# A change to a kernel

A Trainium2 kernel in raw Bass. Each change is traced through the code before it is run; then its result is given, and at the end why.

## The inputs

From the reference program:

~~~python
kernel_name = 'mk_adj_seq_d1_adj_r2_9c2efb'
~~~

The reference program's inputs, by name, type and shape:

~~~text
x: float32 [128, 64, 128]
adj: float32 [128, 64, 64]
L0_gnn_We1: float32 [256, 128]
L0_gnn_be1: float32 [128]
L0_gnn_ge: float32 [128]
L0_gnn_bge: float32 [128]
L0_gnn_We2: float32 [128, 128]
L0_gnn_be2: float32 [128]
L0_gnn_Wn1: float32 [256, 128]
L0_gnn_bn1: float32 [128]
L0_gnn_gn: float32 [128]
L0_gnn_bgn: float32 [128]
L0_gnn_Wn2: float32 [128, 128]
L0_gnn_bn2: float32 [128]
~~~

## The kernel

This version passes the check below. Parts that the changes do not touch are left out, as marked.

~~~python
from contextlib import ExitStack
import numpy as np
import concourse.bass as bass
from concourse import mybir
F32 = mybir.dt.float32
F32R = mybir.dt.float32r
I32 = mybir.dt.int32
ALU = mybir.AluOpType
ACT = mybir.ActivationFunctionType
AXX = mybir.AxisListType.X
B, N, D = 128, 64, 128
PAIRS = B // 2
QUADS = PAIRS // 2
EPS = 1e-5
UNITS = 16
TILES = 8
K_B, K_A, K_S = 0, 64, 96
K_ROWS = 114
SLOT = 32
GS = 132
RUNS = ((0, 3), (3, 6), (6, 8), (8, 11), (11, 14), (14, 16))
RUN_LAG = 1
U_RING = 3
Z_RING = 8
X_RING = 4
NEWTON_C = (0.5 ** (1 / 3), 1.0, 2.0)
R_SCALE = 16.0
RSQRT_MAGIC = 0x5F3759DF - 2 ** 23 / 3
XT, XA, XB, XN, XW = 0, 128, 256, 384, 512
XCOLS = 576
W_A, W_B, BE1_R, GE_R, BGE_R, BE1_C = 0, 128, 256, 384, 512, 640
W1_COLS = 641
WN_A, WN_B, WE2T, BE2_BC, BN1_R, BN2_R, WN2, GN_C, BGN_C = 0, 128, 256, 384, 512, 640, 768, 896, 897
W2_COLS = 898
C_ID, C_MASK, C_ONES, C_ROWS = 0, 128, 384, 512
CONST_COLS = 528
class Quad:
    def __init__(self, c):
        self.c = c
    def __add__(self, d):
        return Quad(self.c + d)
    def __sub__(self, d):
        return Quad(self.c - d)
    def exists(self):
        return 0 <= self.c < QUADS
    def ring(self, n):
        return self.c % n
    def count(self, each=1):
        return (self.c + 1) * each
    def slot_count(self, n, each=16):
        return (self.c // n + 1) * each
    def unit(self, u):
        return self.c * UNITS + u
    def unit_count(self, u):
        return self.unit(u) + 1
    def run_count(self, r):
        return self.c * len(RUNS) + r + 1
def schedule(iteration):
    for c in range(QUADS + 2):
        iteration(Quad(c))
def build(nc, xw, w1_in, w2_in, const_in, select_in, out):
    ctx = ExitStack()
    with ctx:
        def sb(name, shape, dt=F32):
            return ctx.enter_context(nc.sbuf_tensor(name, shape, dt))
        def pb(name, shape):
            return ctx.enter_context(nc.psum_tensor(name, shape, F32))
        def sem(name):
            return ctx.enter_context(nc.semaphore(name))
        def dram(name, shape):
            return nc.dram_tensor(name, shape, F32, kind="Internal").ap()
# ... lines 72 to 75 left out
        w2 = sb("w2", [128, W2_COLS])
        const = sb("const", [128, CONST_COLS])
        select = sb("select", [128, 16 * N])
        ident = const[:, C_ID:C_ID + 128]
# ... lines 80 to 82 left out
        rowmask = const[:, C_ROWS:C_ROWS + 16].rearrange("q (m t) -> q m t", m=4)
        be1_r, ge_r, bge_r = (w1[:, o:o + D] for o in (BE1_R, GE_R, BGE_R))
        bn1_r, bn2_r = (w2[:, o:o + D] for o in (BN1_R, BN2_R))
        wn1 = w2[:, WN_A:WN_A + 2 * D].rearrange("q (m f) -> q m f", m=2)
        mean = sb("mean", [128, 6])
        w1c = sb("w1c", [128, 2, D])
        w_ab = sb("w_ab", [128, 2, D])
        w_h = sb("w_h", [128, D])
        be1c_col = sb("be1c_col", [128, 1])
        be1c_r = sb("be1c_r", [128, D])
        bge_s = sb("bge_s", [128, D])
        bias_hl = sb("bias_hl", [128, 4, D], F32R)
        gconst = sb("gconst", [128, 4, D])
# ... lines 96 to 98 left out
        eps = sb("eps", [128, 2])
        minus_half = sb("minus_half", [128, 2])
        newton_c = sb("newton_c", [128, 3])
        warm = sb("warm", [128, 2])
        xin = sb("xin", [128, X_RING, 2, XCOLS])
        ab = sb("ab", [128, 2, 2, D])
        ab_hl = sb("ab_hl", [128, 2, 2, 2, D], F32R)
        abT = sb("abT", [128, 2, 256])
        sq = sb("sq", [128, 2, 256])
        ve = sb("ve", [128, 2, N])
        y = sb("y", [128, 2, N])
        nt = sb("nt", [128, 2, 2, N])
        std = sb("std", [128, 2, N])
# ... lines 112 to 138 left out
        w1_loaded, w2_loaded = sem("w1_loaded"), sem("w2_loaded")
        const_loaded, select_loaded = sem("const_loaded"), sem("select_loaded")
        x_in = [sem(f"x_in{n}") for n in range(X_RING)]
# ... lines 142 to 146 left out
        centred, gmov_const, lsta_const = sem("centred"), sem("gmov_const"), sem("lsta_const")
        gconst_done = sem("gconst_done")
        fold_in, fold_full, fold_done = sem("fold_in"), sem("fold_full"), sem("fold_done")
        pool_const, ones_done = sem("pool_const"), sem("ones_done")
        abT_full, abT_done, sq_done = sem("abT_full"), sem("abT_done"), sem("sq_done")
        ab_full, ab_done, hi_done, lo_done = sem("ab_full"), sem("ab_done"), sem("hi_done"), sem("lo_done")
        v_full, ve_done, y_done = sem("v_full"), sem("ve_done"), sem("y_done")
        r_done, std_done, s_hi_done, s_done = sem("r_done"), sem("std_done"), sem("s_hi_done"), sem("s_done")
        rT_full, rT_done = sem("rT_full"), sem("rT_done")
        wsel_done, xb_done, vb_done = sem("wsel_done"), sem("xb_done"), sem("vb_done")
        u_full, z_done, g_done, sum_done = sem("u_full"), sem("z_done"), sem("g_done"), sem("sum_done")
        ms_done = [sem(f"ms_done{n}") for n in range(2)]
        mT_full, mT_done = sem("mT_full"), sem("mT_done")
        h_full, h_read, stats_done, mv_done = sem("h_full"), sem("h_read"), sem("stats_done"), sem("mv_done")
        rstd_done, n1_done, n1T_full, g2_done = sem("rstd_done"), sem("n1_done"), sem("n1T_full"), sem("g2_done")
        y_full, out_done = sem("y_full"), sem("out_done")
# ... lines 163 to 167 left out
        def _(sp):
            def load_x(k):
                if k.c >= X_RING:
                    sp.wait_ge(h_full, (k - X_RING).count())
                    sp.wait_ge(xb_done, (k - X_RING).count())
                sp.dma_start(xin[:, k.ring(X_RING)].rearrange("q a c -> q (a c)"), xw[k.c]).then_inc(x_in[k.ring(X_RING)], 16)
            def store_products(k):
                sp.wait_ge(lo_done, k.count())
                sp.dma_start(store_ab[k.c].rearrange("a m l q f -> q (a m l) f"),
                             ab_hl[:].bitcast(F32).rearrange("q a m l f -> q (a m l) f")).then_inc(ab_stored, 16)
            def load_g(k, pair):
                if k.c >= 1:
                    sp.wait_ge(z_done, (k - 1).unit_count(8 * pair + 7))
                if pair == 0:
                    sp.wait_ge(ab_stored, k.count(16))
                gv = gmov[pair][:].bitcast(F32)
                src = store_ab[k.c][pair, 1].rearrange("l (jl ph) f -> (l jl) ph f", ph=4)
                sp.dma_start(gv[K_B:K_A].rearrange("q ph (t f) -> q ph t f", t=4),
                             src.unsqueeze(2).to_broadcast([64, 4, 4, D])).then_inc(g_in[pair], 16)
                src = store_ab[k.c][pair, 0].rearrange("l (r p) f -> (l r) (p f)", p=8)
                sp.dma_start(gv[K_A:K_S].rearrange("q (h par) x -> q h (par x)", h=2),
                             src.unsqueeze(1).to_broadcast([32, 2, 8 * D])).then_inc(g_in[pair], 16)
            def store_std(k):
                sp.wait_ge(s_done, k.count())
                sp.dma_start(store_s[k.c].rearrange("a c q j -> q (a c) j"),
                             s_hl[:].bitcast(F32).rearrange("q a c j -> q (a c) j")).then_inc(s_stored, 16)
            def load_s(k, pair):
                if pair == 0:
                    sp.wait_ge(s_stored, k.count(16))
                lv = lsta[pair][:].bitcast(F32)
                sv = store_s[k.c][pair].rearrange("c (par i) j -> c par (i j)", par=2)
                for par in range(2):
                    sp.dma_start(lv[K_S:K_S + 16, par],
                                 sv[:, par].rearrange("c (tl x) -> c tl x", tl=4)).then_inc(l_in[pair], 16)
            def store_rT(k):
                sp.wait_ge(rT_done, k.count())
                sp.dma_start(store_r[k.c].rearrange("p q e -> q p e"), rT[:]).then_inc(r_stored, 16)
            def load_r(k):
                sp.wait_ge(r_stored, k.count(16))
                sp.dma_start(rwa[k.ring(2)][:].rearrange("q s e -> q (s e)"),
                             store_r[k.c].rearrange("p (jl s) e -> (p jl) (s e)", s=4)).then_inc(r_in[k.ring(2)], 16)
            def store_out(k):
                sp.wait_ge(out_done, k.count())
                sp.dma_start(out_v[k.c], outs[:, k.ring(2)]).then_inc(out_stored[k.ring(2)], 16)
            sp.dma_start(w1[:], w1_in).then_inc(w1_loaded, 16)
            load_x(Quad(0))
            sp.dma_start(const[:], const_in).then_inc(const_loaded, 16)
            sp.dma_start(select[:], select_in).then_inc(select_loaded, 16)
            load_x(Quad(1))
            sp.dma_start(w2[:], w2_in).then_inc(w2_loaded, 16)
            store_products(Quad(0))
            load_g(Quad(0), 0)
# ... lines 220 to 226 left out
            def iteration(k):
                if k.exists():
                    load_g(k, 1)
                    load_s(k, 1)
                if (k - 2).exists():
                    store_out(k - 2)
                if (k + 1).exists():
                    store_std(k + 1)
                    store_rT(k + 1)
                    load_r(k + 1)
                    load_g(k + 1, 0)
                    load_s(k + 1, 0)
                if (k + 3).exists():
                    load_x(k + 3)
                if (k + 2).exists():
                    store_products(k + 2)
            schedule(iteration)
            for n in range(2):
                sp.wait_ge(out_stored[n], QUADS // 2 * 16)
        @block.gpsimd
        def _(pool):
            def squares(k):
                pool.wait_ge(abT_done, k.count())
                if (k - 1).exists():
                    pool.wait_ge(v_full, (k - 1).count())
                nc.gpsimd.tensor_tensor(sq[:], abT[:], abT[:], ALU.mult).then_inc(sq_done, 1)
            def split(k):
                pool.wait_ge(ab_done, k.count())
                if (k - 1).exists():
                    pool.wait_ge(ab_stored, (k - 1).count(16))
                nc.gpsimd.tensor_copy(ab_hl[:, :, :, 0], ab[:]).then_inc(hi_done, 1)
                pool.wait_ge(hi_done, k.count())
                nc.gpsimd.tensor_tensor(ab_hl[:, :, :, 1], ab[:], ab_hl[:, :, :, 0].bitcast(F32),
                                        ALU.subtract).then_inc(lo_done, 1)
            def newton(k):
                pool.wait_ge(y_done, k.count())
                done = 0
                def step(ins):
                    nonlocal done
                    done += 1
                    ins.then_inc(newton_step, 1)
                    pool.wait_ge(newton_step, (k - 2).count(11) + done)
                for n in range(3):
                    step(nc.gpsimd.tensor_tensor(nt[:, 0], y[:], y[:], ALU.mult))
                    step(nc.gpsimd.tensor_tensor(nt[:, 1], nt[:, 0], ve[:], ALU.mult))
                    step(nc.gpsimd.tensor_tensor(nt[:, 0], newton_c[:, n:n + 1].unsqueeze(2).to_broadcast([128, 2, N]), nt[:, 1],
                                                 ALU.subtract))
                    if n < 2:
                        step(nc.gpsimd.tensor_tensor(y[:], y[:], nt[:, 0], ALU.mult))
                pool.wait_ge(rT_full, (k - 1).count())
                nc.gpsimd.tensor_tensor(r[:].rearrange("q jl a h -> q a jl h"),
                                        y[:].rearrange("q a (jl h) -> q a jl h", h=2),
                                        nt[:, 0].rearrange("q a (jl h) -> q a jl h", h=2), ALU.mult).then_inc(r_done, 1)
            def deviations(k):
                pool.wait_ge(r_done, k.count())
                if (k - 1).exists():
                    pool.wait_ge(s_stored, (k - 1).count(16))
                v = ve[:].rearrange("q a (jl h) -> q a jl h", h=2)
                rv = r[:].rearrange("q jl a h -> q a jl h")
# ... lines 286 to 301 left out
            def node_bias(k):
                pool.wait_ge(ms_done[1], k.count())
                if (k - 1).exists():
                    pool.wait_ge(h_read, (k - 1).count())
                nc.gpsimd.tensor_tensor(vb[:], v_r[:].unsqueeze(1).to_broadcast([128, 2, D]),
                                        ms[:, :, D:D + 1].to_broadcast([128, 2, D]), ALU.mult).then_inc(pool_vb, 1)
                pool.wait_ge(pool_vb, k.count())
                nc.gpsimd.tensor_tensor(vb[:], vb[:], bn1_r.unsqueeze(1).to_broadcast([128, 2, D]),
                                        ALU.add).then_inc(vb_done, 1)
            def residual(k):
                if (k - 2).exists():
                    pool.wait_ge(out_done, (k - 2).count())
                nc.gpsimd.tensor_tensor(xb[:, k.ring(2)], xin[:, k.ring(X_RING), :, XN:XN + D],
                                        bn2_r.unsqueeze(1).to_broadcast([128, 2, D]), ALU.add).then_inc(xb_done, 1)
            def normalise(k):
                pool.wait_ge(mv_done, k.count())
                nc.gpsimd.tensor_tensor(vpe[:], mv[:, :, 1], eps[:], ALU.add).then_inc(pool_rstd, 1)
                pool.wait_ge(pool_rstd, k.count())
                nc.gpsimd.tensor_tensor(rstd[:], vpe[:], minus_half[:], ALU.pow).then_inc(rstd_done, 1)
                pool.wait_ge(rstd_done, k.count())
                if (k - 1).exists():
                    pool.wait_ge(n1T_full, (k - 1).count())
                nc.gpsimd.tensor_tensor(n1[:], hpre[:], rstd[:].unsqueeze(2).to_broadcast([128, 2, D]),
                                        ALU.mult).then_inc(n1_done, 1)
            nc.gpsimd.memset(wsel[0][:], 0.0).then_inc(pool_const, 1)
            nc.gpsimd.memset(eps[:], EPS).then_inc(pool_const, 1)
            nc.gpsimd.memset(minus_half[:], -0.5).then_inc(pool_const, 1)
            for n, c in enumerate(NEWTON_C):
                nc.gpsimd.memset(newton_c[:, n:n + 1], 3 * c * c).then_inc(pool_const, 1)
            nc.gpsimd.memset(g[:, :, :, D:D + 1], 1.0).then_inc(ones_done, 1)
            squares(Quad(0))
            pool.wait_ge(pool_const, 6)
            pool.wait_ge(const_loaded, 16)
            split(Quad(0))
            squares(Quad(1))
            select_weights(Quad(0))
            deviations(Quad(0))
            split(Quad(1))
            nc.gpsimd.memset(wsel[1][:], 0.0).then_inc(pool_const, 1)
            pool.wait_ge(pool_const, 7)
            pool.wait_ge(w2_loaded, 16)
            def iteration(k):
                if (k + 1).exists():
                    newton(k + 1)
                    deviations(k + 1)
                    select_weights(k + 1)
                if (k - 1).exists():
                    if k.c == 1:
                        pool.wait_ge(fold_done, 1)
                    node_bias(k - 1)
                if (k + 2).exists():
                    squares(k + 2)
                if (k - 1).exists():
                    residual(k - 1)
                    normalise(k - 1)
                if (k + 2).exists():
                    split(k + 2)
            schedule(iteration)
        @block.scalar
        def _(act):
            def copy_abT(k):
                act.wait_ge(abT_full, k.count())
                if (k - 1).exists():
                    act.wait_ge(v_full, (k - 1).count())
                    act.wait_ge(sq_done, (k - 1).count())
                nc.scalar.activation(abT[:, 0], p[:, 0:256], ACT.Identity, bias=be1c_col[:])
                nc.scalar.copy(abT[:, 1], p[:, 256:512]).then_inc(abT_done, 1)
            def copy_ab(k, src):
                act.wait_ge(ab_full, k.count())
                if (k - 1).exists():
                    act.wait_ge(lo_done, (k - 1).count())
                nc.scalar.copy(ab[:].rearrange("q a m f -> q (a m f)"), src).then_inc(ab_done, 1)
            def copy_rT(k):
                act.wait_ge(rT_full, k.count())
                if (k - 1).exists():
                    act.wait_ge(r_stored, (k - 1).count(16))
                src = (p[:, 256:384] if k.c else first_r).rearrange("q (pt tq p) -> q p tq pt", pt=8, tq=4)
                nc.scalar.copy(rT[:].rearrange("q p (tq pt) -> q p tq pt", tq=4), src).then_inc(rT_done, 1)
            def copy_messages(k, pair):
                act.wait_ge(sum_done, k.run_count(3 * pair + 2))
                if (k - 1).exists():
                    act.wait_ge(mT_full, (k - 1).count())
                    act.wait_ge(vb_done, (k - 1).count())
                nc.scalar.copy(ms[:, pair, 0:D + 1], msg[:, 0:D + 1]).then_inc(ms_done[pair], 1)
            def copy_mT(k):
                act.wait_ge(mT_full, k.count())
                if (k - 1).exists():
                    act.wait_ge(h_full, (k - 1).count())
                nc.scalar.copy(mT[:].rearrange("q a f -> q (a f)"), p[:, 0:256]).then_inc(mT_done, 1)
            def node_gelu(k):
                act.wait_ge(n1T_full, k.count())
                if (k - 1).exists():
                    act.wait_ge(y_full, (k - 1).count())
                nc.scalar.activation(g2T[:].rearrange("q a f -> q (a f)"), p[:, 0:256], ACT.Gelu,
                                     bias=w2[:, BGN_C:BGN_C + 1], scale=w2[:, GN_C:GN_C + 1]).then_inc(g2_done, 1)
            def edge_gelu(k, u):
                act.wait_ge(z_done, k.unit_count(u))
                slot = u % Z_RING
                nc.scalar.activation(g[:, slot, :, 0:D], z[:, slot], ACT.Gelu).then_inc(g_done, 1)
            def lsta_constants(n):
                nc.scalar.copy(lsta[n][:], select[:].unsqueeze(1).to_broadcast([128, 2, 16 * N])).then_inc(lsta_const, 1)
            def gmov_constants(n):
                nc.scalar.copy(gmov[n][K_S:128], gconst[K_S:128].rearrange("q t f -> q (t f)").unsqueeze(1)
                               .to_broadcast([32, 4, 4 * D])).then_inc(gmov_const, 1)
            act.wait_ge(pool_const, 6)
            nc.scalar.activation(warm[:], eps[:], ACT.Gelu)
            act.wait_ge(select_loaded, 16)
            lsta_constants(0)
            act.wait_ge(centred, 1)
            copy_abT(Quad(0))
            copy_ab(Quad(0), first_ab[0])
# ... lines 413 to 415 left out
            copy_rT(Quad(0))
            act.wait_ge(gconst_done, 1)
            for n in range(2):
                gmov_constants(n)
            act.wait_ge(w2_loaded, 16)
            def iteration(k):
                for u in range(UNITS):
                    if k.exists():
                        if u == 0 and k.c == 0:
                            act.wait_ge(ones_done, 1)
                        edge_gelu(k, u)
                    if u == 1 and (k - 1).exists():
                        copy_messages(k - 1, 1)
                    if u == 3 and (k + 2).exists():
                        copy_abT(k + 2)
                    if u == 5:
                        if (k + 1).exists():
                            act.wait_ge(rT_full, (k + 1).count())
                        if (k - 1).exists():
                            copy_mT(k - 1)
                        if (k + 1).exists():
                            copy_rT(k + 1)
                    if u == 10 and k.exists():
                        copy_messages(k, 0)
                    if u == 11 and (k + 2).exists():
                        copy_ab(k + 2, p[:])
                    if u == 13 and (k - 1).exists():
                        node_gelu(k - 1)
            schedule(iteration)
        @block.vector
        def _(dve):
            steps = [0]
            def link(ins):
                steps[0] += 1
                ins.then_inc(dve_step, 1)
                dve.wait_ge(dve_step, steps[0])
            def variance(k):
                dve.wait_ge(v_full, k.count())
                if (k - 1).exists():
                    dve.wait_ge(s_done, (k - 1).count())
                nc.vector.tensor_scalar(ve[:].rearrange("q a j -> q (a j)"), p[:, 256:256 + 2 * N] if k.c else first_v, 0.0, EPS,
                                        ALU.max, ALU.add).then_inc(ve_done, 1)
            def first_guess(k):
                dve.wait_ge(ve_done, k.count())
                nc.vector.tensor_scalar(y[:].bitcast(I32), ve[:].bitcast(I32), -0.5, float(RSQRT_MAGIC), ALU.mult,
                                        ALU.add).then_inc(y_done, 1)
            def first_newton():
                dve.wait_ge(y_done, 1)
                for n, c in enumerate(NEWTON_C):
                    link(nc.vector.scalar_tensor_tensor(out=nt[:, 0], in0=y[:], scalar=-1.0, in1=y[:],
                                                        op0=ALU.mult, op1=ALU.mult))
                    link(nc.vector.tensor_tensor(nt[:, 1], nt[:, 0], ve[:], ALU.mult))
                    if n < 2:
                        link(nc.vector.scalar_tensor_tensor(out=y[:], in0=nt[:, 1], scalar=3 * c * c, in1=y[:],
                                                            op0=ALU.add, op1=ALU.mult))
                    else:
                        for a in range(2):
                            last = nc.vector.scalar_tensor_tensor(
                                out=r[:, :, a],
                                in0=nt[:, 1, a].rearrange("q (jl h) -> q jl h", h=2), scalar=3 * c * c,
                                in1=y[:, a].rearrange("q (jl h) -> q jl h", h=2), op0=ALU.add, op1=ALU.mult)
                        last.then_inc(r_done, 1)
            def node_sum(k):
                dve.wait_ge(h_full, k.count())
                dve.wait_ge(vb_done, k.count())
                if (k - 1).exists():
                    dve.wait_ge(n1_done, (k - 1).count())
                nc.vector.tensor_tensor(hpre[:].rearrange("q a f -> q (a f)"), p[:, 0:256],
                                        vb[:].rearrange("q a f -> q (a f)"), ALU.add).then_inc(h_read, 1)
            def node_stats(k):
                dve.wait_ge(h_read, k.count())
                nc.vector.bn_stats(stats[:, 0], hpre[:, 0])
                nc.vector.bn_stats(stats[:, 1], hpre[:, 1]).then_inc(stats_done, 1)
            def node_mean(k):
                nc.vector.bn_aggr(mv[:, 0], stats[:, 0])
                nc.vector.bn_aggr(mv[:, 1], stats[:, 1]).then_inc(mv_done, 1)
            def finish(k):
                dve.wait_ge(y_full, k.count())
                dve.wait_ge(xb_done, k.count())
                if (k - 2).exists():
                    dve.wait_ge(out_stored[k.ring(2)], (k - 2).slot_count(2))
                nc.vector.tensor_tensor(outs[:, k.ring(2)].rearrange("q a f -> q (a f)"), p[:, 0:256],
                                        xb[:, k.ring(2)].rearrange("q a f -> q (a f)"), ALU.add).then_inc(out_done, 1)
            def scale(k, u):
                dve.wait_ge(u_full, k.unit_count(u))
                if u == 0:
                    dve.wait_ge(r_in[k.ring(2)], k.slot_count(2))
                s, tq = divmod(u, 4)
                rv = rwa[k.ring(2)][:, s, TILES * tq:TILES * (tq + 1)]
                nc.vector.tensor_tensor(z[:, u % Z_RING], up[k.unit(u) % U_RING][:],
                                        rv.unsqueeze(2).to_broadcast([128, TILES, D]), ALU.mult).then_inc(z_done, 1)
            dve.wait_ge(w1_loaded, 16)
            w1v = w1[:, W_A:W_A + 2 * D].rearrange("q (m f) -> q m f", m=2)
            nc.vector.reduce_sum(mean[:, 0:2], w1v, axis=AXX)
            link(nc.vector.reduce_sum(mean[:, 2:3], be1_r, axis=AXX))
            link(nc.vector.tensor_scalar(mean[:, 0:3], mean[:, 0:3], 1.0 / D, None, ALU.mult))
            nc.vector.tensor_scalar(be1c_col[:], w1[:, BE1_C:BE1_C + 1], mean[:, 2:3], None, ALU.subtract)
            nc.vector.tensor_scalar(w1c[:, 0], w1v[:, 0], mean[:, 0:1], None, ALU.subtract)
            link(nc.vector.tensor_scalar(w1c[:, 1], w1v[:, 1], mean[:, 1:2], 1.0 / 64, ALU.subtract, ALU.mult))
            nc.vector.scalar_tensor_tensor(out=w_ab[:, 0], in0=w1c[:, 0], scalar=1 / R_SCALE, in1=ge_r,
                                           op0=ALU.mult, op1=ALU.mult)
            nc.vector.scalar_tensor_tensor(out=w_ab[:, 1], in0=w1c[:, 1], scalar=64 / R_SCALE, in1=ge_r,
                                           op0=ALU.mult, op1=ALU.mult).then_inc(centred, 1)
            nc.vector.tensor_scalar(bge_s[:], bge_r, 1 / R_SCALE ** 2, None, ALU.mult)
            link(nc.vector.tensor_scalar(be1c_r[:], be1_r, mean[:, 2:3], None, ALU.subtract))
            link(nc.vector.scalar_tensor_tensor(out=be1c_r[:], in0=be1c_r[:], scalar=1 / R_SCALE, in1=ge_r,
                                                op0=ALU.mult, op1=ALU.mult))
            sources = ((0, bge_s[:]), (2, be1c_r[:]))
            for m, src in sources:
# ... lines 525 to 528 left out
            link(last)
            dve.wait_ge(const_loaded, 16)
            q = slice(K_S, 128)
            bias = [bias_hl[q, m].bitcast(F32) for m in range(4)]
# ... lines 533 to 539 left out
            for tl in range(4):
                last = nc.vector.scalar_tensor_tensor(out=gconst[q, tl], in0=bias[1], scalar=rowmask[q, 1, tl:tl + 1],
                                                      in1=gconst[q, tl], op0=ALU.mult, op1=ALU.add)
            last.then_inc(gconst_done, 1)
            variance(Quad(0))
            first_guess(Quad(0))
            first_newton()
            variance(Quad(1))
            first_guess(Quad(1))
            dve.wait_ge(w2_loaded, 16)
            nc.vector.reduce_sum(mean[:, 3:5], wn1, axis=AXX)
            link(nc.vector.reduce_sum(mean[:, 5:6], bn1_r, axis=AXX))
            link(nc.vector.tensor_scalar(mean[:, 3:6], mean[:, 3:6], 1.0 / D, None, ALU.mult))
            nc.vector.tensor_scalar(w_h[:], wn1[:, 0], mean[:, 3:4], None, ALU.subtract)
            nc.vector.tensor_scalar(bn1_r, bn1_r, mean[:, 5:6], None, ALU.subtract)
            nc.vector.tensor_scalar(wn1[:, 1], wn1[:, 1], mean[:, 4:5], None, ALU.subtract).then_inc(fold_in, 1)
            def iteration(k):
                for u in range(UNITS):
                    if k.exists():
                        scale(k, u)
                    if u == 0 and k.c == 0:
                        dve.wait_ge(fold_full, 1)
                        nc.vector.tensor_copy(wc[:], p[:, 0:D])
                        nc.vector.tensor_copy(v_r[:], p[:, D:2 * D]).then_inc(fold_done, 1)
                    if u == 2 and (k - 2).exists():
                        finish(k - 2)
                    if u == 10:
                        if (k + 2).exists():
                            dve.wait_ge(v_full, (k + 2).count())
                        if (k - 1).exists():
                            node_sum(k - 1)
                        if (k + 2).exists():
                            variance(k + 2)
                    if u == 11:
                        if (k - 1).exists():
                            node_stats(k - 1)
                        if (k + 2).exists():
                            first_guess(k + 2)
                        if (k - 1).exists():
                            dve.wait_ge(stats_done, (k - 1).count())
                            node_mean(k - 1)
            schedule(iteration)
        @block.tensor
        def _(pe):
            def feature_products(k):
                pe.wait_ge(x_in[k.ring(X_RING)], k.slot_count(X_RING))
                xT = xin[:, k.ring(X_RING), :, XT:XT + 128]
                nc.tensor.matmul(p[:, 0:256], w1c[:, 0], xT, start=True, stop=True)
                nc.tensor.matmul(p[:, 256:512], w1c[:, 1], xT, start=True, stop=True).then_inc(abT_full, 1)
            def node_products(k, dst):
                for a in range(2):
                    nc.tensor.matmul(dst[:, 256 * a:256 * a + D], xin[:, k.ring(X_RING), a, XA:XA + 128], w_ab[:, 0],
                                     start=True, stop=True)
                    last = nc.tensor.matmul(dst[:, 256 * a + D:256 * a + 2 * D], xin[:, k.ring(X_RING), a, XB:XB + 128],
                                            w_ab[:, 1], start=True, stop=True)
                last.then_inc(ab_full, 1)
            def variances(k, dst):
                pe.wait_ge(sq_done, k.count())
                for a in range(2):
                    for t in range(3):
                        for par in range(2):
                            s = slice(128 * a + 64 * par, 128 * a + 64 * par + 64)
                            left, right = ((abT[:, 0, s], abT[:, 1, s]), (sq[:, 0, s], ones_a), (ones_b, sq[:, 1, s]))[t]
                            last = nc.tensor.matmul(dst[64 * par:64 * par + 64, N * a:N * a + N], left, right,
                                                    start=(t == 0), stop=(t == 2))
                last.then_inc(v_full, 1)
            def transpose_r(k, dst):
                pe.wait_ge(r_done, k.count())
                nc.tensor.transpose(dst, r[:].rearrange("q jl a h -> q (jl a h)"), ident).then_inc(rT_full, 1)
            def u_product(k, u):
                pair = u // 8
                if u % 8 == 0:
                    pe.wait_ge(g_in[pair], k.count(32))
                    pe.wait_ge(l_in[pair], k.count(32))
                n = k.unit(u)
                if n >= U_RING:
                    pe.wait_ge(z_done, k.unit_count(u - U_RING))
                h, tq = divmod(u % 8, 4)
                for par in range(2):
                    selector = lsta[pair][0:K_ROWS, par, 256 * tq:256 * tq + 256].rearrange("q (e h) -> q h e", h=2)
                    last = nc.tensor.matmul(up[n % U_RING][:, 4 * par:4 * par + 4, :].rearrange("q t f -> q (t f)"),
                                            selector[:, h], gmov[pair][0:K_ROWS, 2 * h + par, :],
                                            start=True, stop=True)
                last.then_inc(u_full, 1)
# ... lines 624 to 642 left out
            def transpose_messages(k):
                for a in range(2):
                    pe.wait_ge(ms_done[a], k.count())
                for a in range(2):
                    last = nc.tensor.transpose(p[:, 128 * a:128 * a + 128], ms[:, a, 0:D], ident)
                last.then_inc(mT_full, 1)
            def node_hidden(k):
                pe.wait_ge(mT_done, k.count())
                for a in range(2):
                    o = p[:, 128 * a:128 * a + 128]
                    nc.tensor.matmul(o, mT[:, a], wc[:], start=True, stop=False)
                    last = nc.tensor.matmul(o, xin[:, k.ring(X_RING), a, XT:XT + 128], w_h[:], start=False, stop=True)
                last.then_inc(h_full, 1)
            def transpose_n1(k):
                pe.wait_ge(n1_done, k.count())
                for a in range(2):
                    last = nc.tensor.transpose(p[:, 128 * a:128 * a + 128], n1[:, a], ident)
                last.then_inc(n1T_full, 1)
            def node_output(k):
                pe.wait_ge(g2_done, k.count())
                for a in range(2):
                    last = nc.tensor.matmul(p[:, 128 * a:128 * a + 128], g2T[:, a], w2[:, WN2:WN2 + D],
                                            start=True, stop=True)
                last.then_inc(y_full, 1)
            pe.wait_ge(centred, 1)
            feature_products(Quad(0))
            node_products(Quad(0), first_ab[0])
            pe.wait_ge(abT_done, 1)
            feature_products(Quad(1))
            pe.wait_ge(const_loaded, 16)
            variances(Quad(0), first_v)
            node_products(Quad(1), first_ab[1])
            transpose_r(Quad(0), first_r)
            pe.wait_ge(abT_done, 2)
            variances(Quad(1), p[:, 256:384])
            pe.wait_ge(gmov_const, 2)
            def iteration(k):
                nxt, two, prev, old = (k + 1).exists(), (k + 2).exists(), k - 1, k - 2
                for run, (first, end) in enumerate(RUNS):
                    for u in range(first, end):
                        if k.exists():
                            if k.unit(u) == 1:
                                pe.wait_ge(ab_done, 2)
                            if k.unit(u) == 2:
                                pe.wait_ge(rT_done, 1)
                            u_product(k, u)
                    if run == 0 and k.c == 0:
                        pe.wait_ge(w2_loaded, 16)
                        pe.wait_ge(fold_in, 1)
                        pe.wait_ge(ve_done, 2)
                        nc.tensor.matmul(p[:, 0:D], w2[:, WE2T:WE2T + D], wn1[:, 1], start=True, stop=True)
                        nc.tensor.matmul(p[:, D:2 * D], w2[:, BE2_BC:BE2_BC + D], wn1[:, 1], start=True,
                                         stop=True).then_inc(fold_full, 1)
                    if run == 0 and old.exists():
                        node_output(old)
                    if run == 1 and two:
                        if old.exists():
                            pe.wait_ge(out_done, old.count())
                        elif k.c == 0:
                            pe.wait_ge(fold_done, 1)
                        else:
                            pe.wait_ge(ab_done, (k + 1).count())
                        feature_products(k + 2)
                    if run == 2:
                        if two:
                            pe.wait_ge(abT_done, (k + 2).count())
                        elif old.exists():
                            pe.wait_ge(out_done, old.count())
                        if prev.exists():
                            transpose_messages(prev)
                        if nxt:
                            transpose_r(k + 1, p[:, 256:384])
                    if run == 3:
                        if prev.exists():
                            pe.wait_ge(mT_done, prev.count())
                        if nxt:
                            pe.wait_ge(rT_done, (k + 1).count())
                        if prev.exists():
                            node_hidden(prev)
                        if two:
                            variances(k + 2, p[:, 256:384])
                    if run == 4 and two:
                        if prev.exists():
                            pe.wait_ge(h_read, prev.count())
                        pe.wait_ge(ve_done, (k + 2).count())
                        node_products(k + 2, p)
                    if run == 5 and prev.exists():
                        if two:
                            pe.wait_ge(ab_done, (k + 2).count())
                        transpose_n1(prev)
                    of, run_of = (k, run - RUN_LAG) if run >= RUN_LAG else (prev, run - RUN_LAG + len(RUNS))
                    if of.exists():
                        weighted_sum(of, run_of)
            schedule(iteration)
_WEIGHTS = ['We1', 'be1', 'ge', 'bge', 'We2', 'be2', 'Wn1', 'bn1', 'gn', 'bgn', 'Wn2', 'bn2']
# ... lines 738 to 740 left out
    p, jl = np.divmod(np.arange(128), 32)
# ... lines 742 to 760 left out
def kernel(x, adj, **weights):
# ... lines 762 to 771 left out
    def rows(v):
        return np.broadcast_to(v[None, :], (128, D))
    def col(v):
        return v[:, None]
    w1 = np.concatenate([w["We1"][:D], w["We1"][D:], rows(w["be1"]), rows(w["ge"]), rows(w["bge"]), col(w["be1"])], axis=1)
    w2 = np.concatenate([w["Wn1"][:D], w["Wn1"][D:], w["We2"].T, np.broadcast_to(col(w["be2"]), (128, D)), rows(w["bn1"]),
                         rows(w["bn2"]), w["Wn2"], col(w["gn"]), col(w["bgn"])], axis=1)
# ... lines 779 to 782 left out
    for name, a in given.items():
        a = np.ascontiguousarray(a)
        arrays[f"in_{name}"] = a
        args.append(nc.dram_tensor(f"in_{name}", a.shape, mybir.dt.from_np(a.dtype), kind="ExternalInput").ap())
    args.append(nc.dram_tensor("out_x", (B, N, D), F32, kind="ExternalOutput").ap())
# ... lines 788 to 791 left out
~~~

## The check

Each version is built for the chip and then run in the instruction-level simulator with its race detector on. The run must end, and the outputs must be finite and agree with the reference within bounds. A version can fail by a data race, a semaphore race, a deadlock, NaN or inf, wrong values, a read of memory that it has not written, or a refusal by the build. The simulator fills memory that was never written with NaN and refuses most reads of bytes that still belong to an earlier tile.

## Change 1, to the kernel above

~~~diff
--- before.py
+++ after.py
@@ -86,7 +86,7 @@
         wn1 = w2[:, WN_A:WN_A + 2 * D].rearrange("q (m f) -> q m f", m=2)
         mean = sb("mean", [128, 6])
         w1c = sb("w1c", [128, 2, D])
-        w_ab = sb("w_ab", [128, 2, D])
+        ge_s = sb("ge_s", [128, 2, D])
         w_h = sb("w_h", [128, D])
         be1c_col = sb("be1c_col", [128, 1])
         be1c_r = sb("be1c_r", [128, D])
@@ -102,6 +102,7 @@
         warm = sb("warm", [128, 2])
         xin = sb("xin", [128, X_RING, 2, XCOLS])
         ab = sb("ab", [128, 2, 2, D])
+        ab_s = sb("ab_s", [128, 2, 2, D])
         ab_hl = sb("ab_hl", [128, 2, 2, 2, D], F32R)
         abT = sb("abT", [128, 2, 256])
         sq = sb("sq", [128, 2, 256])
@@ -150,6 +151,7 @@
         pool_const, ones_done = sem("pool_const"), sem("ones_done")
         abT_full, abT_done, sq_done = sem("abT_full"), sem("abT_done"), sem("sq_done")
         ab_full, ab_done, hi_done, lo_done = sem("ab_full"), sem("ab_done"), sem("hi_done"), sem("lo_done")
+        ab_scaled = sem("ab_scaled")
         v_full, ve_done, y_done = sem("v_full"), sem("ve_done"), sem("y_done")
         r_done, std_done, s_hi_done, s_done = sem("r_done"), sem("std_done"), sem("s_hi_done"), sem("s_done")
         rT_full, rT_done = sem("rT_full"), sem("rT_done")
@@ -231,11 +233,11 @@
                 if (k - 2).exists():
                     store_out(k - 2)
                 if (k + 1).exists():
+                    load_g(k + 1, 0)
                     store_std(k + 1)
+                    load_s(k + 1, 0)
                     store_rT(k + 1)
                     load_r(k + 1)
-                    load_g(k + 1, 0)
-                    load_s(k + 1, 0)
                 if (k + 3).exists():
                     load_x(k + 3)
                 if (k + 2).exists():
@@ -254,9 +256,12 @@
                 pool.wait_ge(ab_done, k.count())
                 if (k - 1).exists():
                     pool.wait_ge(ab_stored, (k - 1).count(16))
-                nc.gpsimd.tensor_copy(ab_hl[:, :, :, 0], ab[:]).then_inc(hi_done, 1)
+                nc.gpsimd.tensor_tensor(ab_s[:], ab[:], ge_s[:].unsqueeze(1).to_broadcast([128, 2, 2, D]),
+                                        ALU.mult).then_inc(ab_scaled, 1)
+                pool.wait_ge(ab_scaled, k.count())
+                nc.gpsimd.tensor_copy(ab_hl[:, :, :, 0], ab_s[:]).then_inc(hi_done, 1)
                 pool.wait_ge(hi_done, k.count())
-                nc.gpsimd.tensor_tensor(ab_hl[:, :, :, 1], ab[:], ab_hl[:, :, :, 0].bitcast(F32),
+                nc.gpsimd.tensor_tensor(ab_hl[:, :, :, 1], ab_s[:], ab_hl[:, :, :, 0].bitcast(F32),
                                         ALU.subtract).then_inc(lo_done, 1)
             def newton(k):
                 pool.wait_ge(y_done, k.count())
@@ -349,13 +354,13 @@
                     if k.c == 1:
                         pool.wait_ge(fold_done, 1)
                     node_bias(k - 1)
+                    residual(k - 1)
+                if (k + 2).exists():
+                    split(k + 2)
+                if (k - 1).exists():
+                    normalise(k - 1)
                 if (k + 2).exists():
                     squares(k + 2)
-                if (k - 1).exists():
-                    residual(k - 1)
-                    normalise(k - 1)
-                if (k + 2).exists():
-                    split(k + 2)
             schedule(iteration)
         @block.scalar
         def _(act):
@@ -364,15 +369,26 @@
                 if (k - 1).exists():
                     act.wait_ge(v_full, (k - 1).count())
                     act.wait_ge(sq_done, (k - 1).count())
-                nc.scalar.activation(abT[:, 0], p[:, 0:256], ACT.Identity, bias=be1c_col[:])
-                nc.scalar.copy(abT[:, 1], p[:, 256:512]).then_inc(abT_done, 1)
+                left, right = p[:, 0:256], p[:, 256:512]
+                if k.c >= 2:
+                    left = left.rearrange("q (a r p) -> q a p r", a=2, r=16)
+                    right = right.rearrange("q (ap h jl) -> q ap jl h", ap=4, h=2)
+                    dst = (abT[:, 0].rearrange("q (a p r) -> q a p r", a=2, p=8),
+                           abT[:, 1].rearrange("q (ap jl h) -> q ap jl h", ap=4, h=2))
+                else:
+                    dst = abT[:, 0], abT[:, 1]
+                nc.scalar.activation(dst[0], left, ACT.Identity, bias=be1c_col[:])
+                nc.scalar.copy(dst[1], right).then_inc(abT_done, 1)
             def copy_ab(k, src):
                 act.wait_ge(ab_full, k.count())
                 if (k - 1).exists():
                     act.wait_ge(lo_done, (k - 1).count())
+                    act.wait_ge(abT_full, (k - 1).count())
                 nc.scalar.copy(ab[:].rearrange("q a m f -> q (a m f)"), src).then_inc(ab_done, 1)
             def copy_rT(k):
                 act.wait_ge(rT_full, k.count())
+                if (k - 2).exists():
+                    act.wait_ge(h_read, (k - 2).count())
                 if (k - 1).exists():
                     act.wait_ge(r_stored, (k - 1).count(16))
                 src = (p[:, 256:384] if k.c else first_r).rearrange("q (pt tq p) -> q p tq pt", pt=8, tq=4)
@@ -427,18 +443,15 @@
                     if u == 1 and (k - 1).exists():
                         copy_messages(k - 1, 1)
                     if u == 3 and (k + 2).exists():
-                        copy_abT(k + 2)
-                    if u == 5:
-                        if (k + 1).exists():
-                            act.wait_ge(rT_full, (k + 1).count())
-                        if (k - 1).exists():
-                            copy_mT(k - 1)
-                        if (k + 1).exists():
-                            copy_rT(k + 1)
+                        copy_ab(k + 2, p[:])
+                    if u == 5 and (k - 1).exists():
+                        copy_mT(k - 1)
+                    if u == 9 and (k + 1).exists():
+                        copy_rT(k + 1)
                     if u == 10 and k.exists():
                         copy_messages(k, 0)
                     if u == 11 and (k + 2).exists():
-                        copy_ab(k + 2, p[:])
+                        copy_abT(k + 2)
                     if u == 13 and (k - 1).exists():
                         node_gelu(k - 1)
             schedule(iteration)
@@ -512,10 +525,8 @@
             nc.vector.tensor_scalar(be1c_col[:], w1[:, BE1_C:BE1_C + 1], mean[:, 2:3], None, ALU.subtract)
             nc.vector.tensor_scalar(w1c[:, 0], w1v[:, 0], mean[:, 0:1], None, ALU.subtract)
             link(nc.vector.tensor_scalar(w1c[:, 1], w1v[:, 1], mean[:, 1:2], 1.0 / 64, ALU.subtract, ALU.mult))
-            nc.vector.scalar_tensor_tensor(out=w_ab[:, 0], in0=w1c[:, 0], scalar=1 / R_SCALE, in1=ge_r,
-                                           op0=ALU.mult, op1=ALU.mult)
-            nc.vector.scalar_tensor_tensor(out=w_ab[:, 1], in0=w1c[:, 1], scalar=64 / R_SCALE, in1=ge_r,
-                                           op0=ALU.mult, op1=ALU.mult).then_inc(centred, 1)
+            nc.vector.tensor_scalar(ge_s[:, 0], ge_r, 1 / R_SCALE, None, ALU.mult)
+            nc.vector.tensor_scalar(ge_s[:, 1], ge_r, 64 / R_SCALE, None, ALU.mult).then_inc(centred, 1)
             nc.vector.tensor_scalar(bge_s[:], bge_r, 1 / R_SCALE ** 2, None, ALU.mult)
             link(nc.vector.tensor_scalar(be1c_r[:], be1_r, mean[:, 2:3], None, ALU.subtract))
             link(nc.vector.scalar_tensor_tensor(out=be1c_r[:], in0=be1c_r[:], scalar=1 / R_SCALE, in1=ge_r,
@@ -544,8 +555,6 @@
             variance(Quad(0))
             first_guess(Quad(0))
             first_newton()
-            variance(Quad(1))
-            first_guess(Quad(1))
             dve.wait_ge(w2_loaded, 16)
             nc.vector.reduce_sum(mean[:, 3:5], wn1, axis=AXX)
             link(nc.vector.reduce_sum(mean[:, 5:6], bn1_r, axis=AXX))
@@ -558,26 +567,29 @@
                     if k.exists():
                         scale(k, u)
                     if u == 0 and k.c == 0:
+                        dve.wait_ge(v_full, 2)
                         dve.wait_ge(fold_full, 1)
                         nc.vector.tensor_copy(wc[:], p[:, 0:D])
                         nc.vector.tensor_copy(v_r[:], p[:, D:2 * D]).then_inc(fold_done, 1)
-                    if u == 2 and (k - 2).exists():
-                        finish(k - 2)
-                    if u == 10:
-                        if (k + 2).exists():
-                            dve.wait_ge(v_full, (k + 2).count())
+                    if u == 2:
+                        if (k + 1).exists():
+                            dve.wait_ge(v_full, (k + 1).count())
+                        if (k - 2).exists():
+                            finish(k - 2)
+                        if (k + 1).exists():
+                            variance(k + 1)
+                    if u == 3 and (k + 1).exists():
+                        first_guess(k + 1)
+                    if u == 9:
+                        if (k + 1).exists():
+                            dve.wait_ge(rT_full, (k + 1).count())
                         if (k - 1).exists():
                             node_sum(k - 1)
-                        if (k + 2).exists():
-                            variance(k + 2)
-                    if u == 11:
-                        if (k - 1).exists():
-                            node_stats(k - 1)
-                        if (k + 2).exists():
-                            first_guess(k + 2)
-                        if (k - 1).exists():
-                            dve.wait_ge(stats_done, (k - 1).count())
-                            node_mean(k - 1)
+                    if u == 10 and (k - 1).exists():
+                        node_stats(k - 1)
+                    if u == 11 and (k - 1).exists():
+                        dve.wait_ge(stats_done, (k - 1).count())
+                        node_mean(k - 1)
             schedule(iteration)
         @block.tensor
         def _(pe):
@@ -588,11 +600,17 @@
                 nc.tensor.matmul(p[:, 256:512], w1c[:, 1], xT, start=True, stop=True).then_inc(abT_full, 1)
             def node_products(k, dst):
                 for a in range(2):
-                    nc.tensor.matmul(dst[:, 256 * a:256 * a + D], xin[:, k.ring(X_RING), a, XA:XA + 128], w_ab[:, 0],
+                    nc.tensor.matmul(dst[:, 256 * a:256 * a + D], xin[:, k.ring(X_RING), a, XA:XA + 128], w1c[:, 0],
                                      start=True, stop=True)
                     last = nc.tensor.matmul(dst[:, 256 * a + D:256 * a + 2 * D], xin[:, k.ring(X_RING), a, XB:XB + 128],
-                                            w_ab[:, 1], start=True, stop=True)
+                                            w1c[:, 1], start=True, stop=True)
                 last.then_inc(ab_full, 1)
+            def transpose_products(k):
+                pe.wait_ge(ab_done, k.count())
+                for m in range(2):
+                    for a in range(2):
+                        last = nc.tensor.transpose(p[:, 256 * m + 128 * a:256 * m + 128 * a + 128], ab[:, a, m], ident)
+                last.then_inc(abT_full, 1)
             def variances(k, dst):
                 pe.wait_ge(sq_done, k.count())
                 for a in range(2):
@@ -673,8 +691,6 @@
             variances(Quad(0), first_v)
             node_products(Quad(1), first_ab[1])
             transpose_r(Quad(0), first_r)
-            pe.wait_ge(abT_done, 2)
-            variances(Quad(1), p[:, 256:384])
             pe.wait_ge(gmov_const, 2)
             def iteration(k):
                 nxt, two, prev, old = (k + 1).exists(), (k + 2).exists(), k - 1, k - 2
@@ -686,49 +702,54 @@
                             if k.unit(u) == 2:
                                 pe.wait_ge(rT_done, 1)
                             u_product(k, u)
-                    if run == 0 and k.c == 0:
-                        pe.wait_ge(w2_loaded, 16)
-                        pe.wait_ge(fold_in, 1)
-                        pe.wait_ge(ve_done, 2)
-                        nc.tensor.matmul(p[:, 0:D], w2[:, WE2T:WE2T + D], wn1[:, 1], start=True, stop=True)
-                        nc.tensor.matmul(p[:, D:2 * D], w2[:, BE2_BC:BE2_BC + D], wn1[:, 1], start=True,
-                                         stop=True).then_inc(fold_full, 1)
-                    if run == 0 and old.exists():
-                        node_output(old)
+                    if run == 0:
+                        if k.c == 0:
+                            pe.wait_ge(w2_loaded, 16)
+                            pe.wait_ge(fold_in, 1)
+                            pe.wait_ge(abT_done, 2)
+                            nc.tensor.matmul(p[:, 0:D], w2[:, WE2T:WE2T + D], wn1[:, 1], start=True, stop=True)
+                            nc.tensor.matmul(p[:, D:2 * D], w2[:, BE2_BC:BE2_BC + D], wn1[:, 1], start=True,
+                                             stop=True).then_inc(fold_full, 1)
+                        elif k.c == 1:
+                            pe.wait_ge(abT_done, (k + 1).count())
+                        if old.exists():
+                            node_output(old)
+                        if nxt:
+                            variances(k + 1, p[:, 256:384])
                     if run == 1 and two:
                         if old.exists():
                             pe.wait_ge(out_done, old.count())
                         elif k.c == 0:
                             pe.wait_ge(fold_done, 1)
+                        pe.wait_ge(ve_done, (k + 1).count())
+                        node_products(k + 2, p)
+                    if run == 2 and prev.exists():
+                        if two:
+                            pe.wait_ge(ab_done, (k + 2).count())
                         else:
-                            pe.wait_ge(ab_done, (k + 1).count())
-                        feature_products(k + 2)
-                    if run == 2:
-                        if two:
-                            pe.wait_ge(abT_done, (k + 2).count())
-                        elif old.exists():
-                            pe.wait_ge(out_done, old.count())
-                        if prev.exists():
-                            transpose_messages(prev)
-                        if nxt:
-                            transpose_r(k + 1, p[:, 256:384])
+                            if nxt:
+                                pe.wait_ge(ve_done, (k + 1).count())
+                            if old.exists():
+                                pe.wait_ge(out_done, old.count())
+                        transpose_messages(prev)
                     if run == 3:
                         if prev.exists():
                             pe.wait_ge(mT_done, prev.count())
+                            node_hidden(prev)
+                        elif two:
+                            pe.wait_ge(ab_done, (k + 2).count())
                         if nxt:
-                            pe.wait_ge(rT_done, (k + 1).count())
-                        if prev.exists():
-                            node_hidden(prev)
-                        if two:
-                            variances(k + 2, p[:, 256:384])
+                            transpose_r(k + 1, p[:, 256:384])
                     if run == 4 and two:
                         if prev.exists():
                             pe.wait_ge(h_read, prev.count())
-                        pe.wait_ge(ve_done, (k + 2).count())
-                        node_products(k + 2, p)
+                        pe.wait_ge(rT_done, (k + 1).count())
+                        transpose_products(k + 2)
                     if run == 5 and prev.exists():
                         if two:
-                            pe.wait_ge(ab_done, (k + 2).count())
+                            pe.wait_ge(abT_done, (k + 2).count())
+                        elif nxt:
+                            pe.wait_ge(rT_done, (k + 1).count())
                         transpose_n1(prev)
                     of, run_of = (k, run - RUN_LAG) if run >= RUN_LAG else (prev, run - RUN_LAG + len(RUNS))
                     if of.exists():
~~~

### Trace

1. Hunks, in order.
 - `w_ab` is replaced by `ge_s` [128,2,D]. `ab_s` and the semaphore `ab_scaled` are new.
 - SP: `load_g(k + 1, 0)` and `load_s(k + 1, 0)` move ahead within the iteration.
 - Pool `split`: a multiply by `ge_s` into `ab_s` comes first. `residual` and `split` move up and `squares` moves last.
 - ACT: `copy_abT` permutes columns for `k.c >= 2`, `copy_ab` waits on `abT_full`, and `copy_rT` waits on `h_read`. The slots become u = 3, 5, 9, 11.
 - DVE: `ge_s` is computed. `variance`/`first_guess` of k+1 move to u = 2 and 3, the node work to u = 9, 10, 11. The prologue `variance(Quad(1))` goes.
 - PE: `node_products` uses `w1c`, `transpose_products` is new, and the uses of `p` are reordered over runs 0 to 5.

2. Is `ge_s` written before `split(Quad(0))` reads it? `centred` is raised by the second `ge_s` write. PE waits on it, then `ab_full`, `ab_done` and `pool.wait_ge(ab_done, 1)` follow. The two writes are neighbours on DVE, whose queue the Trainium skill calls strict FIFO. The operand `ge_s[:].unsqueeze(1).to_broadcast([128, 2, 2, D])` matches `ab` in shape and lies in SBUF, so Pool may read it. Closed.

3. `ab_s` and `ab` reuse. `split(k)` waits `ab_stored` for k-1, which follows `lo_done`, the last read of `ab_s`. Between its instructions stand `pool.wait_ge(ab_scaled, k.count())` and the `hi_done` wait. `copy_ab(k)` waits `lo_done` (k-1) and `abT_full` (k-1), so the PE transposes have read `ab`. At k = 2 both counts are 2, met by the prologue. Nothing is open here.

4. PSUM `p` at k = 0.
 - Run 0: `abT_done` 2, the fold matmuls, then `variances(1)` into 256:384. DVE at u = 0 waits `v_full` 2 and `fold_full` 1 before reading, so PE has finished writing the bank.
 - Run 1: `fold_done` 1 and `ve_done` 2, then `node_products(2, p)`. ACT's `copy_ab(2)` at u = 3 waits `ab_full` 3.
 - Run 3: `ab_done` 3, then `transpose_r(1)`. ACT's `copy_rT(1)` at u = 9 waits `rT_full` 2.
 - Run 4: `rT_done` 2, then `transpose_products(2)` raises `abT_full` to 3, and `copy_abT(2)` follows at u = 11.
 At k = 1, run 0 waits `abT_done` 3 explicitly, which stands in for the skipped run 5 wait. Every read is fenced.

5. A middle trip, k = 5.
 - Run 0 writes `node_output(3)` and `variances(6)`. DVE at u = 2 waits `v_full` 7 before `finish(3)` and `variance(6)`.
 - Run 1 waits `out_done` 4 and `ve_done` 7. Run 2 waits `ab_done` 8. Run 3 waits `mT_done` 5, then `node_hidden(4)` and `transpose_r(6)`.
 - Could ACT's `copy_rT(6)` and DVE's `node_sum(4)` read the bank together? The Trainium skill (PSUM) counts ACT against DVE reads in one bank and quadrant as a collision. DVE waits `rT_full` 7 first, and ACT waits `h_read` for k-2 = 4, count 5, which `node_sum(4)` raises. Ordered.
 - Run 4 waits `h_read` 5 and `rT_done` 7. Run 5 waits `abT_done` 8 before `transpose_n1(4)`.
 Last trips: with `two` false and `nxt` true, run 2 takes `ve_done` and `out_done` and run 5 takes `rT_done`. With both false, `n1_done` already follows `h_read`.

6. Can the new order deadlock? DVE at u = 2 has done `scale(k, 2)` before waiting for run 0, and PE needs no later `z_done` there. DVE at u = 9 waits for run 3, which follows the issue of unit 10; unit 10 needs `z_done` of unit 7 only. ACT at u = 11 waits for run 4 after unit 13, which needs `z_done` of unit 10. `r_done` 7 needs `y_done` 7 from u = 3. On Pool, `split(k + 2)` needs `ab_done` from u = 3 and `squares(k + 2)` comes last, in time for run 0 of the next iteration. No cycle shows in the printed lines; `weighted_sum`, `deviations` and `select_weights` are partly left out.

7. SP order. `load_s(k + 1, 0)` has no wait on `z_done` of its own. `load_g(k + 1, 0)`, now earlier on the same queue, still waits `z_done` for unit 7 of k before it, and `store_std` still precedes it. `variance(k)` waits `s_done` of k-1, which guards `ve` and `y`. These hold.

8. What order do the columns of `abT` have for k >= 2? `feature_products` used XT order. The transposes give the row order of `ab`, which is XA for m = 0 and XB for m = 1. The packing of `xw` is left out, but `load_g` fixes what the passing code needs. For A it reads `"l (r p) f -> (l r) (p f)"` with p = 8, so row = 8r + p. The phase index is 2h + par, thus p = 4·par + t, and `copy_rT` places node 16·pt + 4·tq + p, that is 16p + r. The new left view `"q (a r p) -> q a p r"` moves column 8r + p to 16p + r. It agrees.

9. The same for B. `load_g` reads `"l (jl ph) f -> (l jl) ph f"`, ph = 4, so row = 4·jl + ph. `u_product` picks `gmov[pair][0:K_ROWS, 2 * h + par, :]` and selector columns `(e h)`, so ph = 2h + par and j = 2·jl + h. Row 4·jl + 2h + par must therefore be node 64·par + 2·jl + h.
 The new right view is `"q (ap h jl) -> q ap jl h"`, ap = 4, h = 2, jl = 32. It takes column 64·par + 32h + jl to 64·par + 2·jl + h.
 Example: destination par = 0, jl = 1, h = 0 (node 2) takes source column 1. By the layout above, column 1 is jl = 0, h = 0, par = 1: node 64, in the other graph. Node 2 lies in column 4.

10. Could XB be laid out as (par, h, jl), so that the new view is right? Then row 4c + ph would have par and h decided by c, and each phase would hold a mix of all four (par, h). The matmul for one par and h would then multiply the wrong rows, and the version before would fail. The printed consumers exclude that layout.

11. Consequence. Quads 0 and 1 use XT order and stay right. From quad 2 on, `variances` pairs each a_i with the wrong b_j, and `sq` is squared from the same wrong columns. So the variance is still the non-negative norm of a mismatched sum; `ALU.max` with 0 and EPS keep it finite. `r` and `std` are then wrong for most edges, so the normalisation before the GELU is wrong, and no NaN follows.

12. Weighing: the semaphores around `p`, `ab`, `ab_s` and `abT` close on the printed lines, and the operands are legal. The fault that is certain on every schedule is the column order of `abT[:, 1]` from the third quad on. The forecast is finite but wrong output; the remaining doubt is the left-out packing of `xw`.

Verdict before the run: it gives wrong values (chance of passing: 10 in 100).

### Result

The version failed with a data race.

~~~text
RaceCondition: Single-core race (core 0)
READ(xin) without proper synchronization with prior op WRITE(xin) that updates x_in2 to 16, but this READ only waited on x_in2 >= 0. The prior op is SDMA packets on HWDGE queue of SP (qSPDynamicHW) engines 0,1,2,3,4,5,6,7,8,9,10,11,12,13,14,15 (#14 on engine 0).
Prior Instruction I-73 :  SP DMACopy out=[dt.float32@xin_set+2304:[[4608, 128], [1, 1152]]] in=[dt.float32@in_xw_set+294912:[[1152, 128], [1, 1152]]] queue=qSPDynamicHW mode=Copy oob_is_err=True cce_op=AluOpType.bypass single_packet=False ant_dge_precooked=True  update:S[x_in2]+=16
Current Instruction I-6505 :  PE Matmult wait:S[ve_done]>=2 out=[dt.float32@p_set:[[512, 128], [1, 128]]] in=[dt.float32@w1c_set:[[256, 128], [1, 128]], dt.float32@xin_set+2432:[[4608, 128], [1, 128]]] start_tensor_calc=True stop_tensor_calc=True tile_size=(128, 128) tile_position=(0, 0) 
~~~

## Trying a fix

PE matmul I-6505 reads `xin` at column 2432 = 2·1152 + 128, ring slot 2 at XA: `node_products(Quad(2), p)`. SP's I-73 loads that slot and raises `x_in2` to 16, but PE never waited on it. Only `feature_products` waits on `x_in`; the change stopped calling it for quads from 2 on, and `node_products` relied on it. The wait belongs in `node_products`, the first reader on PE; `node_hidden` and `load_x` then follow it.

Step 9 gives a second, hidden fault. `load_g` and `u_product` fix XB column 4·jl + 2h + par = 2j + par, with j = 2·jl + h, which must go to 64·par + j. The right view of `copy_abT` reads (par, h, jl) instead. It has to read (j, par) in each pair and write (par, j).

~~~diff
--- before.py
+++ after.py
@@ -373,7 +373,7 @@
                 if k.c >= 2:
                     left = left.rearrange("q (a r p) -> q a p r", a=2, r=16)
-                    right = right.rearrange("q (ap h jl) -> q ap jl h", ap=4, h=2)
+                    right = right.rearrange("q (a j par) -> q a par j", a=2, par=2)
                     dst = (abT[:, 0].rearrange("q (a p r) -> q a p r", a=2, p=8),
-                           abT[:, 1].rearrange("q (ap jl h) -> q ap jl h", ap=4, h=2))
+                           abT[:, 1].rearrange("q (a par j) -> q a par j", a=2, par=2))
                 else:
                     dst = abT[:, 0], abT[:, 1]
@@ -600,4 +600,5 @@
                 nc.tensor.matmul(p[:, 256:512], w1c[:, 1], xT, start=True, stop=True).then_inc(abT_full, 1)
             def node_products(k, dst):
+                pe.wait_ge(x_in[k.ring(X_RING)], k.slot_count(X_RING))
                 for a in range(2):
                     nc.tensor.matmul(dst[:, 256 * a:256 * a + D], xin[:, k.ring(X_RING), a, XA:XA + 128], w1c[:, 0],
~~~

Every quad's `node_products` now waits for its own load, with counts 16, 32 and so on per slot. The next load into the slot waits `h_full`, which follows that wait, so no semaphore race arises. `load_x(k + 2)` is issued in iteration k - 1, so no cycle appears. Both corrected views have the shape [128, 2, 2, 64]. The risk is a further hidden ordering fault among the reordered uses of `p`, or in left-out lines. Chance of passing: 83 in 100.

The patched version passed the check.

The run confirms that the `xin` wait in `node_products` cures the race; nothing was run on a chip. It gives up no part of the change. The view hunk was not tested alone. The outputs that passed include the quads that use the new view, so the pass is in line with its column order; the old view gives a different order. "Only `feature_products` waits" holds for printed lines. "Issued in iteration k - 1" fails at k = 0, where quad 2's load precedes the iterations.

## Why change 1 failed

The deciding rule is from the Trainium skill's DMA page: a load's data has landed only at the full increment of its semaphore. Before the change, `feature_products(k + 2)` waited for it in run 1, and PE's order covered `node_products(k + 2, p)` in run 4. `transpose_products` reads `ab` and brings no such wait. A chip is exposed too: an early matmul would read stale or unloaded `xin`.

The trace in hindsight. Step 4 went wrong. It lists what precedes `node_products(2, p)`, "`fold_done` 1 and `ve_done` 2", and ends "Every read is fenced", but only accesses to `p` were checked. The counts in step 5 are right, but it passes over the same operand. The matmul's operand `xin` was never visited, nor the waits that left with `feature_products`. Step 12's claim that the semaphores close covered only `p`, `ab`, `ab_s` and `abT`.

Steps 9 to 11 argued for a wrong column order of `abT[:, 1]`. The printed consumers support them: `load_g` and `u_product` take B's rows by phase 2h + par, and the old view puts rows of other phases into those places. The packing of XB is left out, but the patched version passed with a different order. The first run stopped at the race and the patched version had the view replaced. This second fault is not the reported one, and finding it did not replace a check of `xin`.

To carry over. When a change drops or replaces a call that contained a DMA wait, list the later reads that relied on it, on that engine and on engines that its semaphores order behind it, and find for each a wait or a chain of waits that still covers it, operand by operand, not only for the output buffer.
